# A change to a kernel

A Trainium2 kernel in raw Bass. Each change is traced through the code before it is run; then its result is given, and at the end why.

## The kernel

This version passes the check below. Parts that the changes do not touch are left out, as marked.

~~~python
from contextlib import ExitStack, contextmanager
import concourse.bass as bass
from concourse import mybir
F32 = mybir.dt.float32
BF16 = mybir.dt.bfloat16
I32 = mybir.dt.int32
ALU = mybir.AluOpType
ACT = mybir.ActivationFunctionType
AX = mybir.AxisListType
P = 128
BIG = 1.0e30
PART = 2
# ... lines 13 to 17 left out
def program(nc, x_in, src, dst, attr, etype, eweight, W1, b1, W2, b2, U1, c1, U2, c2, gW, gb, bn_g, bn_b,
            ln_g, ln_b, rel, qkv_w, qkv_b, out_w, out_b, out):
    N, D = x_in.shape
    E, A = attr.shape
    NREL = rel.shape[0]
    WN = 125
    NW = N // WN
    EJ = E // WN
# ... lines 26 to 28 left out
    T = -(-((E + NW * (P - 1)) // P) // PER_TURN) * PER_TURN
# ... lines 30 to 48 left out
            def sb(name, shape, dt=F32):
                return ctx.enter_context(nc.sbuf_tensor(f"{title}_{name}", shape, dt))
# ... lines 51 to 53 left out
    def pipeline(eng, steps):
        furthest = max(ahead for ahead, _ in steps)
        peeled = -(-furthest // PARTS)
        def straight(parts):
            for at in parts:
                for ahead, f in steps:
                    if 0 <= at + ahead < NQ:
                        f((at + ahead) // PARTS, (at + ahead) % PARTS)
        straight(range(-furthest, 0))
        with eng.Fori(0, TURNS - peeled) as g:
            for p in range(PARTS):
                for ahead, f in steps:
                    f(g + (p + ahead) // PARTS, (p + ahead) % PARTS)
        straight(range((TURNS - peeled) * PARTS, NQ))
    def split_parts(link, x, out3, part_f, rest):
# ... lines 69 to 72 left out
        link(v.tensor_tensor(rest, x, part_f, ALU.subtract))
# ... lines 74 to 76 left out
        link(v.tensor_tensor(rest[b[2], :], rest[b[2], :], part_f[b[2], :], ALU.subtract))
# ... lines 78 to 85 left out
    with outer:
        PS = outer.enter_context(nc.psum_tensor("PS", [P, 8 * 512], F32))
        def bank(b, parts, cols, at=0):
            return PS[0:parts, b * 512 + at:b * 512 + at + cols]
# ... lines 90 to 96 left out
        ident = keep("ident", [P, P])
# ... lines 98 to 103 left out
        iota = keep("iota", [P, P])
# ... lines 105 to 124 left out
        rows1 = keep("rows1", [1, 3, D])
        c1col = keep("c1col", [D, 1])
        vecs = keep("vecs", [WN, 6, D])
        qkvb = keep("qkvb", [1, 3 * D])
        with stage("places") as (sb, sem):
            raw = sb("raw", [P, 4, D])
            relraw = sb("relraw", [96, D])
# ... lines 132 to 138 stand in the diff
            TQ = T // 4
            tcol = sb("tcol", [TQ, 4])
            onehot = sb("onehot", [WN, NW, EJ], BF16)
            cum_all = sb("cum", [P, NW * EJ])
            cum = cum_all[0:WN, :]
            cumw = cum[:, :].rearrange("p (w j) -> p w j", j=EJ)
            kf = H[:, :, :].rearrange("p w d -> p (w d)")[:, 0:5 * EJ].rearrange("p (i j) -> p i j", i=5)
            ki = sb("ki", [WN, EJ], I32)
            place = sb("place", [WN, 2, EJ], I32)
            small = sb("small", [WN, 10, NW])
            smalli = sb("smalli", [WN, 2, NW], I32)
# ... lines 150 to 156 stand in the diff
            assert CHUNKS * RING == EJ and TQ <= P
            rowbuf = sb("rowbuf", [WN, RING, ROW])
            smallbuf = sb("smallbuf", [WN, RING, 5])
# ... lines 160 to 171 stand in the diff
            counted, summed = sem("counted"), sem("summed")
            wins, wins_out, wins_in = sem("wins"), sem("wins_out"), sem("wins_in")
            dve_link, placed = sem("dve_link"), sem("placed")
# ... lines 175 to 181 stand in the diff
                    sp.wait_ge(zero_ready, 1)
                    for i, a in enumerate((dst, src, etype)):
                        sp.dma_start(keys[:, i, :], a.rearrange("(p j) -> p j", p=WN)).then_inc(loaded, 16)
                    sp.dma_start(wts[:, :], eweight.rearrange("(p j) -> p j", p=WN)).then_inc(loaded, 16)
                    sp.wait_ge(zero_ready, 1)
                    z = zeros[:, :].unsqueeze(1).broadcast_to([P, T // ZT, ZT * ROW])
                    sp.dma_start(dst_rows.rearrange("(l g t) c -> l g (t c)", l=P, t=ZT), z).then_inc(zeroed, 16)
                    plain = [(X[:, :, :], by_window(x_in)), (W1a[:, :], W1[0:D, :]), (W1b[:, :], W1[D:D + A, :]),
                             (W2s[:, :], W2), (U1a[:, :], U1[0:D, :]), (U1b[:, :], U1[D:2 * D, :]), (U2s[:, :], U2),
                             (gWs[:, :], gW), (raw[:, 3, :], out_w),
                             (rows1[:, 0, :], b2.unsqueeze(0)), (rows1[:, 1, :], c2.unsqueeze(0)),
                             (rows1[:, 2, :], b1.unsqueeze(0)), (qkvb[:, :], qkv_b.unsqueeze(0)),
                             (c1col[:, :], c1.unsqueeze(1)),
                             (raw[:, 0:3, :], qkv_w.rearrange("(i p) d -> p i d", p=P))]
                    plain += [(relraw[32 * i:32 * i + NREL, :], rel) for i in range(3)]
                    plain += [(vecs[:, i, :], a.partition_broadcast(WN)) for i, a in enumerate((gb, bn_g, bn_b, ln_g, ln_b, out_b))]
                    for o, a in plain:
                        sp.dma_start(o, a).then_inc(weights_in, 16)
                    sp.wait_ge(wins, 2)
# ... lines 201 to 207 left out
                    def load(c):
                        for h, (lo, n) in enumerate(HALF):
                            if not isinstance(c, int):
                                sp.wait_ge(scattered[h], c * (16 * n))
                            sp.dma_start(rowbuf[:, lo:lo + n, 0:A], at[:, bass.ds(c * RING + lo, n), :]).then_inc(attr_in[h], 16)
# ... lines 213 to 215 left out
                    for h, (lo, n) in enumerate(HALF):
                        sp.wait_ge(scattered[h], 16 * n * CHUNKS)
                    sp.wait_ge(weights_in, 16 * len(plain))
                @block.gpsimd
                def _(pool):
                    pool.memset(ones[:, :], 1.0).then_inc(const_made, 1)
                    for t in (iota, iota1):
                        pool.iota(t[:, :], [[1, P]], base=0 if t is iota else 1, channel_multiplier=0,
                                  allow_small_or_imprecise_dtypes=True).then_inc(const_made, 1)
                    pool.iota(wcol[:, :], [[1, NW]], base=0, channel_multiplier=0,
                              allow_small_or_imprecise_dtypes=True).then_inc(const_made, 1)
                    pool.iota(tcol[:, :], [[1, 4]], base=0, channel_multiplier=4,
                              allow_small_or_imprecise_dtypes=True).then_inc(const_made, 1)
                    pool.iota(lane[:, :], [[0, 1]], base=0, channel_multiplier=1,
# ... lines 230 to 236 stand in the diff
                                       pattern=[[1, P]], channel_multiplier=-1).then_inc(consts, 1)
                    pool.wait_ge(zeroed, 16)
                    def send(c):
                        for h, (lo, n) in enumerate(HALF):
                            pool.wait_ge(staged, c * 2 + (h + 1))
                            pool.sem_inc(staged_seen, 1)
                            pool.wait_ge(attr_in[h], c * 16 + 16)
                            pool.sem_inc(staged_seen, 1)
                            for j in range(lo, lo + n):
                                pool.indirect_dma_start(
                                    out=dst_rows, in_=rowbuf[:, j, :], in_offset=None,
                                    out_offset=bass.IndirectOffsetOnAxis(ap=placebuf[:, j:j + 1], axis=0)
# ... lines 249 to 251 left out
                @block.scalar
                def _(act):
                    act.wait_ge(turned, 1)
                    act.copy(qkvT[:, :], bank(0, P, 3 * D)).then_inc(turned_out, 1)
                    act.copy(outT[:, :], bank(1, P, D)).then_inc(turned_out, 1)
                    act.wait_ge(placed, 1)
                    def put(c):
# ... lines 259 to 268 stand in the diff
                        put(c)
# ... lines 270 to 286 stand in the diff
                        for s in range(RING):
                            pe.wait_ge(spotted, c * RING + (s + 1))
                            spot = spots[:, s % SLOTS, :]
                            for i in range(3):
                                last = nc.tensor.matmul(bank(CODE_BANK[i], P, T), spot[:, T + i * P:T + (i + 1) * P],
                                                        spot[:, 0:T], start=False, stop=False)
                            last.then_inc(spots_used, 1)
                    for i in range(3):
                        last = nc.tensor.matmul(bank(CODE_BANK[i], P, T), zeros_b[:, 0:P], zeros_b[:, :], start=False, stop=True)
                    last.then_inc(decoded_in, 1)
                @block.vector
                def _(dve):
                    link = Chain(dve, dve_link)
                    v = nc.vector
                    v.memset(relraw[:, :], 0.0)
                    v.memset(zeros_b[:, :], 0.0)
                    v.memset(zeros[:, :], 0.0).then_inc(zero_ready, 1)
                    link(v.memset(meta[:, :, :], 0.0))
# ... lines 305 to 318 stand in the diff
                        for op, bound, sign in ((ALU.is_lt, 0.0, -1.0), (ALU.is_ge, float(WN), 1.0)):
                            link(v.tensor_scalar(fix, lo, bound, sign, op, ALU.mult))
                            link(v.tensor_tensor(hi, hi, fix, ALU.add))
                            link(v.scalar_tensor_tensor(out=lo, in0=fix, scalar=-float(WN), in1=lo, op0=ALU.mult, op1=ALU.add))
                        if k == 0:
                            link(v.tensor_scalar(meta[:, :, 1], lo, 1.0, None, ALU.add))
                        else:
                            link(v.tensor_scalar(fix, lo, 1.0, 32.0, ALU.add, ALU.mult))
                            link(v.tensor_copy(lo, keys[:, 2, :]))
                            link(v.tensor_tensor(fix, fix, lo, ALU.add))
                            link(v.tensor_copy(lo, keys[:, 0, :]))
                            link(v.scalar_tensor_tensor(out=fix, in0=fix, scalar=4096.0, in1=lo, op0=ALU.mult, op1=ALU.add))
# ... lines 331 to 339 stand in the diff
                        link(v.tensor_copy(ends, cumw[:, :, EJ - 1]))
                        link(v.tensor_copy(count[:, 0:1], ends[:, 0:1]))
                        v.tensor_tensor(count[:, 1:NW], ends[:, 1:NW], ends[:, 0:NW - 1], ALU.subtract).then_inc(counted, 1)
                        dve.wait_ge(summed, k + 1)
                        total = bank(4 + k, WN, NW)
                        link(v.tensor_scalar(smalli[:, 0, :], total, float(P - 1), None, ALU.add))
                        link(v.tensor_scalar(smalli[:, 1, :], smalli[:, 0, :], 7, None, ALU.arith_shift_right))
                        link(v.tensor_copy(tiles, smalli[:, 1, :]))
                        link(v.tensor_tensor_scan(tcum, tiles, tiles, 0.0, ALU.add, ALU.max))
                        if k == 0:
                            link(v.tensor_scalar(last_tile[:, :], tcum[0:1, :], -1.0, 0.0, ALU.add, ALU.max))
                        link(v.tensor_tensor(off, tcum, tiles, ALU.subtract))
                        link(v.tensor_scalar(off, off, float(P), -1.0, ALU.mult, ALU.add))
# ... lines 353 to 360 stand in the diff
                        link(v.tensor_copy(fix, place[:, k, :]))
                        link(v.scalar_tensor_tensor(out=lo, in0=fix, scalar=-float(P), in1=acc_place, op0=ALU.mult, op1=ALU.add))
# ... lines 363 to 388 stand in the diff
                    v.tensor_copy(ones_b[:, :], ones[:, :])
                    v.tensor_copy(ident_b[:, :], ident[:, :])
                    v.tensor_scalar(ident128[:, :], ident[:, :], float(P), None, ALU.mult)
                    v.tensor_scalar(lane_diag[:, :], ident[:, :], lane[:, 0:1], None, ALU.mult)
                    dve.wait_ge(weights_in, 16 * 24)
                    hi_, rest = relpart[:, 0, :], relpart[:, 1, :]
                    split_parts(link, relraw[:, :], relS, hi_, rest)
                    code, codei = cum_all[:, 0:T], cum_all[:, T:2 * T].bitcast(I32)
                    parti = cum_all[:, 2 * T:3 * T].bitcast(I32)
                    dve.wait_ge(decoded_in, 1)
                    link(v.tensor_copy(code, bank(CODE_BANK[2], P, T)))
                    for i, unit in ((1, 256.0), (0, 65536.0)):
                        link(v.scalar_tensor_tensor(out=code, in0=bank(CODE_BANK[i], P, T), scalar=unit, in1=code,
                                                    op0=ALU.mult, op1=ALU.add))
                    link(v.tensor_copy(codei, code))
                    for i, shift, mask in ((0, 0, 4095), (1, 12, 31), (2, 17, 127)):
                        link(v.tensor_scalar(parti, codei, shift, mask, ALU.arith_shift_right, ALU.bitwise_and))
# ... lines 406 to 411 left out
        def over_windows(col):
            return col.unsqueeze(2).broadcast_to([WN, NW, D])
        def over_nodes(row):
            return row.unsqueeze(1).broadcast_to([WN, NW, D])
        mean, var, std, rstd = (stat[:, i, :] for i in range(4, 8))
        def normalise(dve, link, squared, rooted, n, src_, eps=1e-5):
# ... lines 418 to 420 left out
            link(v.tensor_tensor(aux[:, :, :], src_, over_windows(mean), ALU.subtract))
# ... lines 422 to 434 left out
        def product(title, source, weight, bias, width, prepare, prepare_root, finish, store, at_end=None):
            with stage(title) as (sb, sem):
# ... lines 437 to 440 left out
                picked, turned, turned_out = sem("picked"), sem("turned"), sem("turned_out")
                mixed, finished, stored = sem("mixed"), sem("finished"), sem("stored")
                stride = 256 if width <= 256 else 512
                with nc.Block() as block:
                    @block.vector
                    def _(dve):
                        link = Chain(dve, link_sem)
                        prepare(dve, link, squared, rooted)
                        dve.sem_inc(ready, 1)
                        dve.sem_inc(finished, 1)
# ... lines 451 to 457 left out
                    def _(act):
                        prepare_root(act, squared, rooted)
                        act.wait_ge(ready, 1)
                        with act.Fori(0, NW // BATCH) as g:
                            act.wait_ge(turned, g + 1)
                            act.copy(st[:, :, :], source[:, bass.ds(g * BATCH, BATCH), :]).then_inc(picked, 1)
                            act.wait_ge(turned, g + 2)
                            act.wait_ge(mixed, g + 1)
                            act.copy(hT[:, :, :], banks(0, 256, BATCH, D, WN)).then_inc(turned_out, 1)
                    @block.tensor
                    def _(pe):
                        pe.sem_inc(turned, 1)
                        pe.sem_inc(mixed, 1)
                        with pe.Fori(0, NW // BATCH) as g:
# ... lines 472 to 474 left out
                            last.then_inc(turned, 1)
                            pe.wait_ge(turned_out, g + 1)
# ... lines 477 to 492 left out
        def edge_pass(kind, table, meta, off, name):
            with stage(name) as (sb, sem):
# ... lines 495 to 499 left out
                    S = sb("S", [P, PARTS, PART, WN])
# ... lines 501 to 505 left out
                s_ready, turned, turned_out, mixed, used = (sem("s_ready"), sem("turned"), sem("turned_out"),
# ... lines 507 to 567 left out
                with nc.Block() as block:
                    @block.gpsimd
                    def _(pool):
                        def gather(g, p):
                            pool.wait_ge(idx_ready, part(g, p) + 1)
                            pool.sem_inc(idx_seen, 1)
# ... lines 574 to 581 left out
                    def _(sp):
                        if kind == "mlp":
                            def fetch(g, p):
                                sp.wait_ge(turned, part(g, p) + 1)
# ... lines 586 to 588 left out
                        if kind == "score":
# ... lines 590 to 592 left out
                            for p in range(PARTS):
                                sp.sem_inc(stored[p], 16)
# ... lines 595 to 597 left out
                        if kind == "attend":
# ... lines 599 to 601 left out
                            pipeline(sp, [(0, fetch_v)])
                    @block.scalar
                    def _(act):
                        if kind != "gcn":
                            act.sem_inc(turned_out, 2)
                        act.sem_inc(made, MSGS)
                        if AHEAD:
                            act.sem_inc(meta_ready, PARTS)
                        if kind not in ("mlp", "attend"):
                            act.wait_ge(index_made, 1)
                        def pick(g, p):
# ... lines 613 to 615 left out
                            if kind == "mlp":
                                act.wait_ge(rows_in[p], g * 16 + 16)
                                act.copy(slot[:, p, :], rows[:, p, :, A]).then_inc(idx_ready, 1)
                            else:
                                act.copy(slot[:, p, :], index[:, tile(g, p)]).then_inc(idx_ready, 1)
                        def pick_meta(g, p):
                            act.wait_ge(released, part(g, p) + 1)
                            if kind == "gcn":
                                act.copy(lanes[:, p, :], meta[:, tile(g, p), 1])
                            m = rows[:, p, :, A:ROW] if kind == "mlp" else meta[:, tile(g, p), :]
                            act.copy(mslot[:, p, :, :], m).then_inc(meta_ready, 1)
                        def evacuate(g, p):
                            q = part(g, p)
                            parts = {"mlp": A, "rel": 96}.get(kind, WN)
                            act.wait_ge(turned, q + (1 + AHEAD))
                            act.wait_ge(mixed, q + 1)
                            act.copy(lt[0:parts, p % 2, :, :], turned_at(p, parts) if kind == "mlp" else turned_b(p, parts)).then_inc(turned_out, 1)
                        def relu(g, p):
# ... lines 634 to 637 left out
                            act.copy(hm[:, p % MSGS, :, D], mslot[:, p, :, 2]).then_inc(made, 1)
                        def exponent(g, p):
# ... lines 640 to 642 left out
                            nc.scalar.activation(hm[:, p % MSGS, :, D:D + HEADS], dsc[:, p % MSGS, :, :], ACT.Exp,
                                                 scale=float(HD) ** -0.5).then_inc(made, 1)
                        def copy_nodes(g, p):
                            act.wait_ge(s_ready, part(g, p) + 1)
                            act.wait_ge(turned, part(g, p) + 1)
                            act.copy(Sb[:, p, :, :], S[:, p, :, :]).then_inc(nodes_ready, 1)
                        def save_sorted(g, p):
                            act.wait_ge(mixed, part(g, p) + 3)
                            act.copy(tmeta[:, tile(g, p), :], mixed_at(p, P, 2)).then_inc(used, 1)
                        def pick_scores(g, p):
# ... lines 653 to 657 left out
                            t = bass.ds(n * G, G)
                            act.copy(dsel[:, s, 0, :, :], scores[:, t, :])
                            act.copy(dsel[:, s, 1, :, :], tmeta[:, t, 1].unsqueeze(2).broadcast_to([P, G, HEADS])).then_inc(picked, 1)
                        def evacuate_lanes(g, p):
                            if p % GROUP == GROUP - 1:
                                act.wait_ge(lanes_turned, group(g, p) + 1)
                                act.copy(dlT[:, p // GROUP, :], bank(0, R, P, P)).then_inc(dl_out, 1)
                        def evacuate_maxima(g, p):
                            if p % GROUP == GROUP - 1:
                                act.wait_ge(back, group(g, p) + 1)
                                act.wait_ge(kept, group(g, p) + 1)
                                act.copy(mrhs[:, p // GROUP, :, 0:HEADS],
                                         bank(1, P, R).rearrange("e (t h) -> e t h", t=G)).then_inc(back_out, 1)
                        if kind == "score":
                            act.wait_ge(cleared, 2)
                            act.sem_inc(back_out, 1)
                        if kind == "mlp":
                            pipeline(act, [(8, pick), (6, pick_meta), (4, evacuate), (2, relu)])
                        elif kind == "gcn":
                            act.sem_inc(used, PARTS)
                            pipeline(act, [(8, pick), (6, pick_meta), (2, save_sorted)])
                        elif kind == "score":
                            pipeline(act, [(18, pick), (16, pick_meta), (14, evacuate), (11, pick_scores), (9, evacuate_lanes),
                                           (6, evacuate_maxima)])
# ... lines 682 to 688 stand in the diff
                        if AHEAD:
                            pe.sem_inc(turned, PARTS)
                        if kind != "score":
                            pe.sem_inc(released, PARTS)
                        if kind == "rel":
                            pe.wait_ge(cleared, 1)
                        def turn(g, p):
                            q = part(g, p)
                            pe.wait_ge(turned_out, q + 1)
                            if kind == "mlp":
                                pe.wait_ge(rows_in[p], g * 16 + 16)
                                pe.sem_inc(pe_seen, 1)
                            else:
                                pe.wait_ge(nodes_ready if kind == "attend" else s_ready, q + 1)
                            for k in range(PART):
                                if kind == "mlp":
                                    last = nc.tensor.transpose(turned_at(p, A)[:, k, :], rows[:, p, k, 0:A], ident[:, :])
# ... lines 706 to 709 left out
                            last.then_inc(turned, 1)
                        def spread_keys(g, p):
                            pe.wait_ge(turned_out, part(g, p) + 1)
                            pe.wait_ge(meta_ready, part(g, p) + 1)
                            for k in range(PART):
                                o = turned_at(p, P)[:, k, :]
                                nc.tensor.matmul(o, lanes[:, p, k:k + 1].broadcast_to([P, P]), ident128[:, :], start=True, stop=False)
                                last = nc.tensor.matmul(o, ones_b[:, :], lane_diag[:, :], start=False, stop=True)
                            last.then_inc(turned, 1)
                        regs = [pe.alloc_register(f"{name}_pe_window{i}") for i in range(MSGS * PART)]
                        def mix(g, p):
                            q = part(g, p)
                            if kind in ("score", "attend") and p % MSGS == 0:
                                pe.load(regs, off[0:1, bass.ds(g * PER_TURN + p * PART, MSGS * PART)])
                            at = [pe.snap(regs[p % MSGS * PART + k], min_val=0, max_val=(NW - 1) * PITCH) for k in range(PART)] if kind in ("score", "attend") else None
                            pe.wait_ge(turned_out, q + 3)
                            pe.wait_ge(used, q + PARTS - 1)
                            for k in range(PART):
# ... lines 728 to 734 left out
                                elif kind == "score":
                                    for i in range(3):
                                        last = nc.tensor.matmul(mixed_at(p, P, D)[:, k, :], lhs[0:WN, :],
                                                                QM3[:, i, bass.ds(at[k], D)], start=(i == 0), stop=(i == 2))
                                else:
                                    last = nc.tensor.matmul(mixed_at(p, P, 3 * HEADS)[:, k, :], lhs[0:WN, :],
                                                            QM3[:, :, bass.ds(at[k] + D, HEADS)], start=True, stop=True)
                            last.then_inc(mixed, 1)
                        def total(g, p):
# ... lines 744 to 758 left out
                        def turn_scores(g, p):
# ... lines 760 to 763 left out
                            pe.sem_inc(pe_seen, 1)
                            pe.wait_ge(picked, n + 1)
                            pe.sem_inc(pe_seen, 1)
                            nc.tensor.transpose(bank(0, R, P), dsel[:, s, 0, :, :].rearrange("e t h -> e (t h)"), ident[:, :])
                            nc.tensor.transpose(bank(0, R, P, P), dsel[:, s, 1, :, :].rearrange("e t h -> e (t h)"),
                                                ident[:, :]).then_inc(lanes_turned, 1)
                        def turn_back(g, p):
# ... lines 771 to 774 left out
                            pe.sem_inc(pe_seen, 1)
                            pe.wait_ge(scanned, n + 2)
                            pe.sem_inc(pe_seen, 1)
                            nc.tensor.transpose(bank(1, P, R), best[:, s, :], ident[0:R, 0:R]).then_inc(back, 1)
# ... lines 779 to 782 left out
                            pe.wait_ge(runs_ready, part(g, p) + (1 + 2 * GROUP))
                            for i in range(p % GROUP * PART, (p % GROUP + 1) * PART):
                                last = nc.tensor.matmul(spread_at(p)[:, i * (HEADS + 1):(i + 1) * (HEADS + 1)], S8[:, s, i, :],
                                                        mrhs[:, s, i, :], start=True, stop=True)
                            last.then_inc(spread, 1)
                        if kind == "score":
                            pe.wait_ge(off_ready, 1)
# ... lines 790 to 796 stand in the diff
                        if kind not in ("mlp", "attend"):
                            v.tensor_copy(index[:, :], meta[:, :, 0]).then_inc(index_made, 1)
                        if kind == "score":
                            v.memset(first[:, :, :], 1.0).then_inc(cleared, 1)
                            v.memset(mrhs[:, :, :, :], 1.0).then_inc(cleared, 1)
                            v.tensor_copy(off_f[:, :], off[:, :]).then_inc(off_ready, 1)
                            dve.wait_ge(off_spread, 1)
                            link = Chain(dve, link2)
                            link(v.tensor_copy(window_of[:, :], bank(7, WN, T)))
# ... lines 806 to 808 left out
                            dve.sem_inc(kept, 2)
                            dve.sem_inc(runs_ready, 2 * GROUP)
                            dve.sem_inc(scanned, 1)
                        else:
                            v.memset(hm[:, :, :, :], 1.0).then_inc(cleared, 1)
                            v.memset(acc[:, :, :], 0.0).then_inc(cleared, 1)
                            dve.sem_inc(added, 4)
                        dve.wait_ge(cleared, 2)
                        if kind != "gcn":
                            dve.sem_inc(used, PARTS)
                        if kind == "gcn":
                            dve.sem_inc(turned_out, 2)
                        if kind == "score":
                            dve.sem_inc(released, PARTS)
                        if kind == "attend":
                            dve.sem_inc(msg_ready, PARTS)
                        def one_hot(g, p):
# ... lines 826 to 830 left out
                            if kind == "gcn":
                                for k in range(PART):
                                    last = v.tensor_scalar(S[:, p, k, :], iota1[:, 0:WN], mslot[:, p, k, 1:2],
                                                           mslot[:, p, k, 2:3], ALU.is_equal, ALU.mult)
                            else:
                                last = v.tensor_tensor((Sb if kind == "score" else S)[:, p, :, :], iota1[:, 0:WN].unsqueeze(1).broadcast_to([P, PART, WN]),
                                                       dl(p).unsqueeze(2).broadcast_to([P, PART, WN]), ALU.is_equal)
                            if kind == "rel":
                                last = v.tensor_tensor(toh[:, p, :, :].rearrange("e k (c r) -> e k c r", c=3),
                                                       iota[:, 0:32].unsqueeze(1).unsqueeze(1).broadcast_to([P, PART, 3, 32]),
                                                       mslot[:, p, :, 1:2].unsqueeze(2).broadcast_to([P, PART, 3, 32]), ALU.is_equal)
                            last.then_inc(s_ready, 1)
                        def sort_tile(g, p):
                            q = part(g, p)
                            dve.wait_ge(turned, q + 1)
# ... lines 846 to 851 left out
                            v.tensor_tensor(lt[:, p % 2, :, :], iota[:, :].unsqueeze(1).broadcast_to([P, PART, P]),
                                            rank[:, p % 2, :].unsqueeze(2).broadcast_to([P, PART, P]),
                                            ALU.is_equal).then_inc(turned_out, 1)
# ... lines 855 to 866 left out
                        def score(g, p):
# ... lines 868 to 872 left out
                            dve.sem_inc(product_done, 1)
# ... lines 874 to 876 left out
                        def join_greatest(g, p):
# ... lines 878 to 880 left out
                        def shift(g, p):
# ... lines 882 to 884 left out
                            v.tensor_tensor(dsc[:, p % MSGS, :, :], scores[:, tile(g, p), :], dmax[:, p % MSGS, :, :],
                                            ALU.subtract).then_inc(shifted, 1)
                        def weigh(g, p):
# ... lines 888 to 890 left out
                            for k in range(PART):
                                last = v.tensor_tensor(
                                    hm[:, p % MSGS, k, 0:D].rearrange("e (h d) -> e h d", h=HEADS),
                                    gbuf[:, p, k, :].rearrange("e (h d) -> e h d", h=HEADS),
                                    hm[:, p % MSGS, k, D:D + HEADS].unsqueeze(2).broadcast_to([P, HEADS, HD]), ALU.mult)
# ... lines 896 to 898 left out
                        def add_up(g, p):
                            q = part(g, p)
                            if p % MSGS == 0:
                                dve.load(regs, off[0:1, bass.ds(g * PER_TURN + p * PART, MSGS * PART)])
                                at[:] = [dve.snap(r, min_val=0, max_val=(NW - 1) * PITCH) for r in regs]
                            dve.wait_ge(released, q + PARTS + 1)
                            for k in range(PART):
                                dve.wait_ge(added, q * 2 + (k + 3))
                                a = acc[:, k, bass.ds(at[p % MSGS * PART + k], WIDTH)]
                                v.tensor_tensor(a, summed_at(p, WIDTH)[:, k, :], a, ALU.add).then_inc(added, 1)
                        def scan(g, p):
# ... lines 910 to 917 left out
                            v.tensor_tensor_scan(best[:, s, :], reset[:, s, :], bank(0, R, P), 0.0, ALU.add,
# ... lines 919 to 921 left out
                        def run_nodes(g, p):
                            s, t = p // GROUP, slice(p % GROUP * PART, (p % GROUP + 1) * PART)
                            v.tensor_tensor(S8[:, s, t, :], iota1[:, 0:WN].unsqueeze(1).broadcast_to([P, PART, WN]),
                                            dsel[:, s, 1, t, 0].unsqueeze(2).broadcast_to([P, PART, WN]),
                                            ALU.is_equal).then_inc(runs_ready, 1)
                        def keep_best(g, p):
# ... lines 928 to 932 left out
                            v.tensor_scalar(gap[:, s, :], m[:, HEADS, :], 1.0, -1.0, ALU.min, ALU.add).then_inc(gap_ready, 1)
                            dve.wait_ge(gap_ready, n + 1)
                            v.scalar_tensor_tensor(out=cand[:, :, bass.ds(n * G, G)],
                                                   in0=gap[:, s, :].unsqueeze(1).broadcast_to([WN, HEADS, G]),
                                                   scalar=BIG, in1=m[:, 0:HEADS, :], op0=ALU.mult, op1=ALU.add).then_inc(kept, 1)
                        pipeline(dve, {"mlp": [(5, one_hot), (2, add_gathered), (0, add_up)],
# ... lines 939 to 945 stand in the diff
                            greatest.n = 2
                            for h in range(HEADS):
                                greatest(v.tensor_tensor_scan(cand[:, h, :], window_reset[:, :], cand[:, h, :], 0.0, ALU.add, ALU.max))
                            with dve.Fori(0, NW // 5) as g:
                                dve.load(regs[0:5], last_tile[0:1, bass.ds(g * 5, 5)])
                                ends = [dve.snap(r, min_val=0, max_val=T - 1) for r in regs[0:5]]
                                for i in range(5):
                                    v.tensor_copy(qmw[:, bass.ds(g * 5 + i, 1), D:D + HEADS],
                                                  cand[:, :, bass.ds(ends[i], 1)].rearrange("p h t -> p t h")).then_inc(gap_ready, 1)
# ... lines 955 to 958 left out
        product("rows0", H, W1a[:, :], rows1[:, 2, :], D, first_norm, lambda act, s, r: root(act, s, r, 1),
                lambda g, rows, _: nc.vector.tensor_copy(aux[:, bass.ds(g * BATCH, BATCH), :], rows),
                lambda _: [(by_window(tab_p), aux[:, :, :])])
        edge_pass("mlp", tab_p, None, off_d, "layer0")
        with stage("update0") as (sb, sem):
# ... lines 964 to 967 left out
            agg_ready, st_ready, turned, a_out, h_out = (sem("agg_ready"), sem("st_ready"), sem("turned"), sem("a_out"),
# ... lines 969 to 972 left out
            with nc.Block() as block:
                @block.vector
                def _(dve):
                    v = nc.vector
                    v.tensor_scalar(dmeta[:, 0:T, 3], dmeta[:, 0:T, 1], float(P), lane[:, 0:1], ALU.mult, ALU.add).then_inc(keyed, 1)
                    dve.sem_inc(added, 1)
                    with dve.Fori(0, NW // BATCH) as g:
                        w = bass.ds(g * BATCH, BATCH)
# ... lines 981 to 984 left out
                        dve.wait_ge(turned, g + 1)
# ... lines 986 to 989 left out
                def _(act):
                    with act.Fori(0, NW // BATCH) as g:
                        act.wait_ge(added, g + 1)
                        act.copy(st[:, :, :], H[:, bass.ds(g * BATCH, BATCH), :]).then_inc(st_ready, 1)
                        act.wait_ge(turned, g + 1)
                        act.copy(aT[:, :, :], banks(0, 256, BATCH, D, WN)).then_inc(a_out, 1)
                        act.copy(cT[:, :, :], banks(6, 128, BATCH, 1, WN)).then_inc(a_out, 1)
                        act.wait_ge(mixed2, g + 1)
                        act.copy(aT[:, :, :], banks(0, 256, BATCH, D, WN)).then_inc(mixed2_out, 1)
# ... lines 999 to 1001 left out
                def _(pe):
                    with pe.Fori(0, NW // BATCH) as g:
                        pe.wait_ge(agg_ready, g + 1)
                        pe.wait_ge(st_ready, g + 1)
                        for i in range(BATCH):
                            nc.tensor.transpose(bank(0, D, WN, i * 256), agg[:, i, 0:D], ident[0:WN, 0:WN])
                            nc.tensor.transpose(bank(3, D, WN, i * 256), st[:, i, :], ident[0:WN, 0:WN])
                            last = nc.tensor.transpose(bank(6, 1, WN, i * 128), agg[:, i, D + 1:D + 2], ident[0:WN, 0:WN])
                        last.then_inc(turned, 1)
                        pe.wait_ge(a_out, g * 2 + 2)
                        for i in range(BATCH):
                            nc.tensor.matmul(bank(0, D, WN, i * 256), W2s[:, :], aT[:, i, :], start=True, stop=False)
                            last = nc.tensor.matmul(bank(0, D, WN, i * 256), rows1[:, 0, :], cT[:, i, :], start=False, stop=True)
# ... lines 1015 to 1017 left out
                        for i in range(BATCH):
                            nc.tensor.matmul(bank(3, D, WN, i * 256), U1a[:, :], hT[:, i, :], start=True, stop=False)
                            last = nc.tensor.matmul(bank(3, D, WN, i * 256), U1b[:, :], aT[:, i, :], start=False, stop=True)
                        last.then_inc(mixed1, 1)
                        pe.wait_ge(relu_out, g + 1)
                        for i in range(BATCH):
                            nc.tensor.matmul(bank(0, WN, D, i * 256), uT[:, i, :], U2s[:, :], start=True, stop=False)
# ... lines 1025 to 1040 left out
        with stage("update1") as (sb, sem):
            link_sem, squared, rooted, summed = sem("link"), sem("squared"), sem("rooted"), sem("summed")
            elu_in, elu_out, col_in, stored, done = sem("elu_in"), sem("elu_out"), sem("col_in"), sem("stored"), sem("done")
            brow = sb("brow", [WN, 4, D])
            with nc.Block() as block:
                @block.vector
                def _(dve):
# ... lines 1048 to 1063 left out
                    v.tensor_scalar(brow[:, 1, :], bank(1, WN, D), 1.0 / N, 1e-5, ALU.mult, ALU.add).then_inc(squared, 1)
# ... lines 1065 to 1076 left out
                    dve.sem_inc(done, 1)
# ... lines 1078 to 1097 left out
        def hop_end(title, last_hop, table_out):
            with stage(title) as (sb, sem):
                link_sem, squared, rooted, stored, done = sem("link"), sem("squared"), sem("rooted"), sem("stored"), sem("done")
                with nc.Block() as block:
                    @block.vector
                    def _(dve):
# ... lines 1104 to 1117 left out
                        dve.sem_inc(done, 1)
# ... lines 1119 to 1185 left out
~~~

## The check

Each version is built for the chip and then run in the instruction-level simulator with its race detector on. The run must end, and the outputs must be finite and agree with the reference within bounds. A version can fail by a data race, a semaphore race, a deadlock, NaN or inf, wrong values, a read of memory that it has not written, or a refusal by the build. The simulator fills memory that was never written with NaN and refuses most reads of bytes that still belong to an earlier tile. The race detector takes semaphore waits and drains, with what follows from them, as order. Queue order serves between TensorE's matmuls and transposes, except in the row-tile case below; on another engine it does not order a compute instruction's write after an earlier compute instruction's read, whatever the distance. It also counts as data races, when nothing orders them, two engines on one PSUM bank and 32-partition quadrant, reads included; two matmuls from different row tiles of one tiling mode into one bank and quadrant; and two Pool instructions in which different Q7 cores both read or both write the same 16 partitions, the cores being counted from each operand's start partition. A wait on an engine's compute instruction covers its earlier compute instructions. Most reads of SBUF or PSUM bytes last written under another tensor's name are refused, padding included.

## Change 1, to the kernel above

~~~diff
--- before.py
+++ after.py
@@ -132,7 +132,7 @@
             relpart = sb("relpart", [96, 2, D])
             keys = sb("keys", [WN, 3, EJ], I32)
             wts = sb("wts", [WN, EJ])
-            ZT = 8
+            ZT = 4
             zeros = sb("zeros", [P, ZT * ROW])
             lower = sb("lower", [P, P])
             wcol = sb("wcol", [WN, NW])
@@ -150,7 +150,8 @@
             wcmp = sb("wcmp", [TQ, 4, NW])
             wval = sb("wval", [TQ, 4])
             wvali = sb("wvali", [TQ, 2, 4], I32)
-            meta = sb("meta", [WN, EJ, 9])
+            meta = sb("meta", [WN, EJ, 4])
+            codes = sb("codes", [WN, EJ, 5])
             RING = 17
             HALF = [(0, 9), (9, 8)]
             CHUNKS = EJ // RING
@@ -160,12 +161,14 @@
             placebuf = sb("placebuf", [WN, RING], I32)
             tiles_b = sb("tiles_b", [WN, T], BF16)
             zeros_b = sb("zeros_b", [WN, T], BF16)
+            iota_b = sb("iota_b", [WN, P], BF16)
+            hi_b = sb("hi_b", [WN, EJ], BF16)
             SLOTS = HALF[0][1]
             LAG = HALF[1][1]
             CODE = T + 3 * P
             assert T <= 512 and SLOTS * CODE <= NW * EJ and NREL <= 32 and N <= 4096
             spots = onehot[:, :, :].rearrange("p w j -> p (w j)")[:, 0:SLOTS * CODE].rearrange("p (s c) -> p s c", c=CODE)
-            CODE_BANK = (6, 7, 0)
+            CODE_BANK = (6, 7, 2)
             loaded, zero_ready, zeroed = sem("loaded"), sem("zero_ready"), sem("zeroed")
             const_made, consts = sem("const_made"), sem("consts")
             weights_in, turned, turned_out = sem("weights_in"), sem("turned"), sem("turned_out")
@@ -175,7 +178,7 @@
             attr_in = [sem(f"attr_in{h}") for h in range(2)]
             scattered = [sem(f"scattered{h}") for h in range(2)]
             staged, staged_seen = sem("staged"), sem("staged_seen")
-            spotted, spots_used, decoded_in = sem("spotted"), sem("spots_used"), sem("decoded_in")
+            codes_in, spotted, spots_used, decoded_in = sem("codes_in"), sem("spotted"), sem("spots_used"), sem("decoded_in")
             with nc.Block() as block:
                 @block.sync
                 def _(sp):
@@ -230,7 +233,9 @@
                               allow_small_or_imprecise_dtypes=True).then_inc(const_made, 1)
                     pool.iota(tiles_b[:, :], [[1, T]], base=-(T // 2), channel_multiplier=0,
                               allow_small_or_imprecise_dtypes=True).then_inc(const_made, 1)
-                    pool.wait_ge(const_made, 7)
+                    pool.iota(iota_b[:, :], [[1, P]], base=0, channel_multiplier=0,
+                              allow_small_or_imprecise_dtypes=True).then_inc(const_made, 1)
+                    pool.wait_ge(const_made, 8)
                     pool.affine_select(out=ident[:, :], in_=ones[:, :], compare_op=ALU.is_equal, fill=0.0, base=0,
                                        pattern=[[-1, P]], channel_multiplier=1).then_inc(consts, 1)
                     pool.affine_select(out=lower[:, :], in_=ones[:, :], compare_op=ALU.is_gt, fill=0.0, base=0,
@@ -259,10 +264,8 @@
                         for h, (lo, n) in enumerate(HALF):
                             if not isinstance(c, int):
                                 act.wait_ge(scattered[h], c * (16 * n))
-                                act.wait_ge(spotted, c * RING + (lo + n - RING))
                             j = bass.ds(c * RING + lo, n)
                             act.copy(rowbuf[:, lo:lo + n, A:ROW], meta[:, j, 0:4])
-                            act.copy(smallbuf[:, lo:lo + n, :], meta[:, j, 4:9])
                             act.copy(placebuf[:, lo:lo + n], place[:, 0, j]).then_inc(staged, 1)
                     put(0)
                     with act.Fori(1, CHUNKS) as c:
@@ -270,17 +273,17 @@
                 @block.tensor
                 def _(pe):
                     pe.wait_ge(consts, 2)
-                    pe.wait_ge(weights_in, 16 * 24)
-                    for i in range(3):
-                        nc.tensor.transpose(bank(0, P, D, i * D), raw[:, i, :], ident[:, :])
-                    nc.tensor.transpose(bank(1, P, D), raw[:, 3, :], ident[:, :]).then_inc(turned, 1)
                     for k in range(2):
+                        if k == 1:
+                            pe.wait_ge(weights_in, 16 * 24)
+                            for i in range(3):
+                                nc.tensor.transpose(bank(0, P, D, i * D), raw[:, i, :], ident[:, :])
+                            nc.tensor.transpose(bank(1, P, D), raw[:, 3, :], ident[:, :]).then_inc(turned, 1)
                         pe.wait_ge(counted, k + 1)
                         nc.tensor.matmul(bank(2 + k, WN, NW), lower[0:WN, 0:WN], small[:, 1, :], start=True, stop=True)
                         nc.tensor.matmul(bank(4 + k, P, NW), ones[0:WN, :], small[:, 1, :], start=True,
                                          stop=True).then_inc(summed, 1)
-                    pe.wait_ge(turned_out, 2)
-                    pe.wait_ge(placed, 1)
+                    pe.wait_ge(placed, 2)
                     for i in range(3):
                         nc.tensor.matmul(bank(CODE_BANK[i], P, T), zeros_b[:, 0:P], zeros_b[:, :], start=True, stop=False)
                     with pe.Fori(0, CHUNKS) as c:
@@ -305,14 +308,13 @@
                     for m in (dmeta, smeta, tmeta):
                         link(v.memset(m[:, T:T + PER_TURN, :], 0.0))
                     link(v.memset(smeta[:, 0:T, 3], 0.0))
-                    dve.wait_ge(const_made, 7)
+                    dve.wait_ge(const_made, 8)
                     dve.wait_ge(loaded, 64)
+                    link(v.tensor_copy(meta[:, :, 0], keys[:, 1, :]))
                     link(v.tensor_copy(meta[:, :, 2], wts[:, :]))
                     kv, hi, lo, fix, acc_place = (kf[:, i, :] for i in range(5))
                     for k in range(2):
                         link(v.tensor_copy(kv, keys[:, k, :]))
-                        if k == 1:
-                            link(v.tensor_copy(meta[:, :, 0], kv))
                         link(v.tensor_scalar(ki[:, :], kv, 1.0 / WN, None, ALU.mult))
                         link(v.tensor_copy(hi, ki[:, :]))
                         link(v.scalar_tensor_tensor(out=lo, in0=hi, scalar=-float(WN), in1=kv, op0=ALU.mult, op1=ALU.add))
@@ -331,9 +333,11 @@
                             link(v.tensor_copy(place[:, 1, :], fix))
                             for i, (shift, mask) in enumerate(((16, 255), (8, 255), (0, 255))):
                                 link(v.tensor_scalar(ki[:, :], place[:, 1, :], shift, mask, ALU.arith_shift_right, ALU.bitwise_and))
-                                link(v.tensor_copy(meta[:, :, 6 + i], ki[:, :]))
-                        link(v.tensor_tensor(onehot[:, :, :], hi.unsqueeze(1).broadcast_to([WN, NW, EJ]),
-                                             wcol[:, :].unsqueeze(2).broadcast_to([WN, NW, EJ]), ALU.is_equal))
+                                link(v.tensor_copy(codes[:, :, 2 + i], ki[:, :]))
+                        link(v.tensor_copy(hi_b[:, :], hi))
+                        for w in range(NW):
+                            last = v.tensor_scalar(onehot[:, w, :], hi_b[:, :], wcol[:, w:w + 1], None, ALU.is_equal)
+                        link(last)
                         flat = onehot[:, :, :].rearrange("p w j -> p (w j)")
                         link(v.tensor_tensor_scan(cum[:, :], flat, flat, 0.0, ALU.add, ALU.max))
                         ends, count, tiles, tcum, off = (small[:, i, :] for i in range(5))
@@ -353,8 +357,10 @@
                         link(v.tensor_tensor(off, off, bank(2 + k, WN, NW), ALU.add))
                         link(v.tensor_tensor(off, off, ends, ALU.subtract))
                         link(v.tensor_tensor(off, off, count, ALU.add))
-                        link(v.tensor_tensor(cumw, cumw, off.unsqueeze(2).broadcast_to([WN, NW, EJ]), ALU.add))
-                        link(v.tensor_tensor(cumw, cumw, onehot[:, :, :], ALU.mult))
+                        for w in range(NW):
+                            last = v.scalar_tensor_tensor(out=cumw[:, w, :], in0=cumw[:, w, :], scalar=off[:, w:w + 1],
+                                                          in1=onehot[:, w, :], op0=ALU.add, op1=ALU.mult)
+                        link(last)
                         link(v.tensor_reduce(acc_place, cumw.rearrange("p w j -> p j w"), AX.X, ALU.add))
                         link(v.tensor_copy(ki[:, :], acc_place))
                         link(v.tensor_scalar(place[:, k, :], ki[:, :], 7, None, ALU.arith_shift_right))
@@ -363,26 +369,27 @@
                         if k == 0:
                             link(v.scalar_tensor_tensor(out=place[:, 0, :], in0=lo, scalar=float(T), in1=fix, op0=ALU.mult,
                                                         op1=ALU.add))
+                            dve.sem_inc(placed, 1)
                         else:
-                            link(v.tensor_copy(meta[:, :, 5], lo))
-                            link(v.tensor_scalar(meta[:, :, 4], fix, float(T // 2), None, ALU.subtract))
+                            link(v.tensor_copy(codes[:, :, 1], lo))
+                            link(v.tensor_scalar(codes[:, :, 0], fix, float(T // 2), None, ALU.subtract))
+                            dve.sem_inc(placed, 1)
                         link(v.tensor_tensor(wcmp[:, :, :], tcum[0:TQ, :].unsqueeze(1).broadcast_to([TQ, 4, NW]),
                                              tcol[:, :].unsqueeze(2).broadcast_to([TQ, 4, NW]), ALU.is_le))
                         link(v.tensor_reduce(wval[:, :], wcmp[:, :, :], AX.X, ALU.add))
                         v.tensor_scalar(wvali[:, k, :], wval[:, :], float(NW - 1), float(PITCH), ALU.min,
                                         ALU.mult).then_inc(wins, 1)
-                    dve.wait_ge(wins, 2)
-                    dve.sem_inc(placed, 1)
                     dve.sem_inc(spots_used, LAG)
                     with dve.Fori(0, CHUNKS) as c:
                         for h, (lo_, n) in enumerate(HALF):
-                            dve.wait_ge(staged, c * 2 + (h + 1))
+                            v.tensor_copy(smallbuf[:, lo_:lo_ + n, :], codes[:, bass.ds(c * RING + lo_, n), :]).then_inc(codes_in, 1)
+                            dve.wait_ge(codes_in, c * 2 + (h + 1))
                             for s in range(lo_, lo_ + n):
                                 dve.wait_ge(spots_used, c * RING + (s + 1))
                                 spot = spots[:, s % SLOTS, :]
                                 v.tensor_scalar(spot[:, 0:T], tiles_b[:, :], smallbuf[:, s, 0:1], None, ALU.is_equal)
                                 for i in range(3):
-                                    last = v.tensor_scalar(spot[:, T + i * P:T + (i + 1) * P], iota[0:WN, :], smallbuf[:, s, 1:2],
+                                    last = v.tensor_scalar(spot[:, T + i * P:T + (i + 1) * P], iota_b[:, :], smallbuf[:, s, 1:2],
                                                            smallbuf[:, s, 2 + i:3 + i], ALU.is_equal, ALU.mult)
                                 last.then_inc(spotted, 1)
                     dve.wait_ge(consts, 2)
@@ -682,7 +689,7 @@
                         elif kind == "rel":
                             pipeline(act, [(8, pick), (6, pick_meta), (4, evacuate)])
                         else:
-                            pipeline(act, [(10, pick_meta), (8, copy_nodes), (7, evacuate), (4, exponent)])
+                            pipeline(act, [(9, pick_meta), (7, copy_nodes), (6, evacuate), (3, exponent)])
                     @block.tensor
                     def _(pe):
                         pe.sem_inc(mixed, 2)
@@ -790,7 +797,7 @@
                             nc.tensor.matmul(bank(7, WN, T), ones[0:1, 0:WN], off_f[:, :], start=True, stop=True).then_inc(off_spread, 1)
                         pipeline(pe, {"mlp": [(4, turn), (3, mix), (1, total)], "rel": [(4, turn), (3, mix), (1, total)],
                                       "gcn": [(4, spread_keys), (2, mix), (1, total)], "score": [(14, turn), (13, mix), (10, turn_scores), (7, turn_back), (1, spread_maxima)],
-                                      "attend": [(7, turn), (6, mix), (1, total)]}[kind])
+                                      "attend": [(6, turn), (5, mix), (1, total)]}[kind])
                     @block.vector
                     def _(dve):
                         v = nc.vector
@@ -939,7 +946,7 @@
                                        "gcn": [(5, one_hot), (3, sort_tile), (0, add_up)],
                                        "rel": [(5, one_hot), (2, times_relation), (0, add_up)],
                                        "score": [(15, one_hot), (12, score), (8, scan), (3, run_nodes), (0, keep_best)],
-                                       "attend": [(9, one_hot), (5, join_greatest), (4, shift), (2, weigh), (0, add_up)]}[kind])
+                                       "attend": [(8, one_hot), (4, join_greatest), (3, shift), (2, weigh), (0, add_up)]}[kind])
                         if kind == "score":
                             dve.wait_ge(kept, GROUPS + 2)
                             greatest = Chain(dve, cleared)
~~~

### Trace

1. The hunks in order.
   - `ZT` goes 8 → 4, so `zeros` halves.
   - `meta` [WN, EJ, 9] splits into `meta` (4 columns) and `codes` (5 columns).
   - `iota_b` and `hi_b` (BF16) are new. `CODE_BANK` goes (6,7,0) → (6,7,2).
   - Semaphore `codes_in` is new.
   - Pool gains one iota, and `const_made` waits become 8.
   - ACT `put` loses the `spotted` wait and the `smallbuf` copy.
   - PE: the weight transposes (banks 0, 1) move into k == 1. The `turned_out` wait goes, and `placed` is awaited at 2.
   - DVE: `meta[:, :, 0]` is filled early, `onehot` and `cumw` are built per window, and `placed` is incremented in both k passes. The `wins` wait goes, and DVE fills `smallbuf` itself.
   - "attend": upstream steps on ACT, PE and DVE run one part less ahead.

2. `ZT`. The zeroing uses `"(l g t) c -> l g (t c)"` with t=ZT. T was divisible by 8 under the passing code, so 4 divides it. The source [P, T // 4, 4*ROW] covers the same bytes. With T ≤ 512 there are at most 128·128 = 16384 runs, 1024 per DMA engine, far under the 65,535 per-engine limit in the Trainium skill's page on DMA. Closed.

3. Space. `meta` plus `codes` equals the old `meta`. Added: 256 bytes and 2·EJ bytes. Removed: 16·ROW bytes. EJ and A are not printed, so no total can be formed; growth is a few hundred bytes at most for plausible sizes.

4. Are all columns of the split buffers written? `meta` is memset whole. Column 0 comes from `keys[:, 1, :]` (src, the value `kv` held at k == 1), column 2 from `wts`, column 1 at k == 0, and column 3 stays 0. `codes` columns 2, 3, 4 are written in the i loop, 1 from `lo`, and 0 from `fix` minus T//2. The readers use `smallbuf` 0 for tile, 1 for lane and 2+i for the code byte, which matches the old order 4, 5, 6+i.

5. Constants. Increments of `const_made`: ones, iota, iota1, wcol, tcol, lane, tiles_b, iota_b = 8. Both waits say 8. `iota_b` holds 0..127 and `hi_b` holds window numbers below NW (N ≤ 4096, WN = 125, so at most 32); both are exact in BF16. All Pool outputs start at partition 0, so each core keeps its own partitions.

6. ACT now starts after `placed` ≥ 1, during DVE's k == 1. Does DVE then write what ACT reads? ACT reads `meta[:, j, 0:4]` and `place[:, 0, j]`. The k == 1 pass writes `place[:, 1, :]`, `codes`, `ki`, `small`, `onehot`, `cum` and `kf`; its old `meta[:, :, 0]` copy is deleted. No overlap.
   `dve.sem_inc(placed, 1)` is a sequencer increment, so it needs completion before it. The body of `Chain` is left out. But `link(v.tensor_copy(count[:, 0:1], ...))` is followed directly by plain instructions that read linked results, so `link` must wait after the instruction. Closed, and both `placed` increments come from DVE in order.

7. PE order. k=0: `counted` ≥ 1, then matmuls into banks 2 and 4. k=1: `weights_in` ≥ 384 (plain is 15+3+6 = 24), transposes into banks 0 and 1, then `counted` ≥ 2 and banks 3 and 5. SP issues those weights before its `wins` wait, so nothing circles. ACT waits `turned` before `placed`, and PE reaches `turned` without ACT. While DVE reads banks 4 and 2 of k=0, PE touches only 0 and 1; banks 3 and 5 wait for `counted` ≥ 2.

8. Bank 2 as code bank. The last DVE read is `bank(2 + k, WN, NW)` at k=0, linked. PE writes it after `placed` ≥ 2, later. ACT's reads of banks 0 and 1 may now overlap code matmuls, but those go to 6, 7 and 2. Dropping `turned_out` ≥ 2 is therefore harmless. The opening `start=True` matmul covers P partitions and T columns, clearing the bits as the Trainium skill's PSUM page requires. The final DVE read follows `decoded_in`.

9. Per-window `onehot`. Each `v.tensor_scalar(onehot[:, w, :], hi_b[:, :], wcol[:, w:w + 1], ...)` writes a disjoint slice, and `link(last)` covers the earlier ones. `hi_b` is rewritten at k=1 after linked work. In `cumw`, (cumw + off)·onehot equals the two old operations. Input and output are the same addresses in lockstep, `off` is linked, and operands all start at partition 0.

10. `smallbuf` reuse on DVE: is the write in trip c after the reads of trip c-1? Queue order does not suffice.
    - Half 0 writes rows 0..8, read by s=0..8 of the previous trip. Before it, DVE waited `codes_in` ≥ (c-1)*2+2, incremented by a DVE instruction issued after those reads, so they are covered.
    - Half 1 writes rows 9..16. DVE has waited `codes_in` ≥ c*2+1, whose instruction follows the reads s=9..16.
    - c=0 waits 1 then 2; the last trip waits 2·CHUNKS-1 then 2·CHUNKS.
    The RAW is closed by each wait. ACT no longer touches the buffer, so its dropped `spotted` wait has no other job: `rowbuf` and `placebuf` are guarded by `scattered`.

11. `spots` aliases `onehot`. The last `onehot` read is linked. With LAG 8, the wait `c * RING + (s + 1)` means PE finished index q-8. The shortest slot distance is 8 (s=9 in slot 0, then s=0 of the next trip). Exact fit, unchanged.

12. Removed `wins` wait. At k=1 `wval` is rewritten after many linked instructions following the k=0 reader. After k=1 nothing rewrites `wval` or `wvali` in the printed lines, and SP waits `wins` ≥ 2.

13. "attend" cycle test, tick t.
    - ACT: pick_meta t+9, nodes t+7, evacuate t+6, exponent t+3. PE: turn t+6, mix t+5, total t+1. DVE: one_hot t+8, join t+4, shift t+3, weigh t+2, add_up t.
    - turn(t+6) needs nodes from ACT t-1. evacuate(t+6) needs turn of PE t. mix(t+5) needs evacuate of ACT t-1. join(t+4) needs mix of PE t-1.
    - exponent(t+3) needs shift of DVE t, and weigh(t+2) needs exponent of ACT t-1. total(t+1) needs weigh of DVE t-1, and add_up(t) needs total of PE t-1. No cycle.
    - Slot-release waits on `released` now ask for older parts relative to the tick, which is easier.
    Several wait lines (640-642, 744-758, 878-890) are left out.

14. Register loads in `mix` occur at `p % MSGS == 0`. Starting the loop at a part that is not a multiple of `MSGS` would land mid-group; with `MSGS` = 5, part 5 does not. Registers keep their values over the back-edge, each call snaps afresh, and "score" starts at 13 with the same code. The straight prologue loads part 0 first. Closed.

15. Weighing. No fault was found. The riskiest new access is DVE's own rewrite of `smallbuf`, closed by `dve.wait_ge(codes_in, c * 2 + (h + 1))`. What remains is the unprinted space total and the unprinted attend waits. The forecast is a pass.

Verdict before the run: it passes the check (chance of passing: 87 in 100).

### Result

The version passed the check.

## Why change 1 passed

A near version failed with a data race:

~~~text
RaceCondition: Single-core race (core 0)
WRITE(places_meta) without proper synchronization with prior op READ(places_meta) which is Activation instruction #3, but this WRITE is only synchronized with Activation instructions through #0.
Prior Instruction I-218 : ACT TensorCopy wait:S[places_placed]>=1 out=[dt.float32@places_rowbuf_set+64:[[1156, 125], [68, 9], [1, 4]]] in=[dt.float32@places_meta_set:[[3825, 125], [9, 9], [1, 4]]] 
Current Instruction I-538 : DVE TensorCopy wait:S[places_dve_link]>=42 out=[dt.float32@places_meta_set:[[3825, 125], [9, 425]]] in=[dt.float32@H_set:[[3200, 125], [1, 425]]]  update:S[places_dve_link]++1
~~~

From that version to this one (the hunks that bear on the fault; 3 others are left out):

~~~diff
--- before.py
+++ after.py
@@ -151,5 +151,6 @@
             wval = sb("wval", [TQ, 4])
             wvali = sb("wvali", [TQ, 2, 4], I32)
-            meta = sb("meta", [WN, EJ, 9])
+            meta = sb("meta", [WN, EJ, 4])
+            codes = sb("codes", [WN, EJ, 5])
             RING = 17
             HALF = [(0, 9), (9, 8)]
@@ -310,10 +311,9 @@
                     dve.wait_ge(const_made, 8)
                     dve.wait_ge(loaded, 64)
+                    link(v.tensor_copy(meta[:, :, 0], keys[:, 1, :]))
                     link(v.tensor_copy(meta[:, :, 2], wts[:, :]))
                     kv, hi, lo, fix, acc_place = (kf[:, i, :] for i in range(5))
                     for k in range(2):
                         link(v.tensor_copy(kv, keys[:, k, :]))
-                        if k == 1:
-                            link(v.tensor_copy(meta[:, :, 0], kv))
                         link(v.tensor_scalar(ki[:, :], kv, 1.0 / WN, None, ALU.mult))
                         link(v.tensor_copy(hi, ki[:, :]))
~~~

The easiest place to break was the early start of ACT. `placed` is now incremented once inside k == 0, so `put(0)` copies `meta[:, j, 0:4]` into `rowbuf` while DVE runs its k == 1 pass.

Nothing makes DVE wait for that copy, so k == 1 must not write those columns. `link(v.tensor_copy(meta[:, :, 0], keys[:, 1, :]))` keeps this right by filling column 0 before the loop, hence before the first `placed` increment. The semaphore then orders ACT's read after it.

The near version kept `if k == 1:` with `link(v.tensor_copy(meta[:, :, 0], kv))`. Its message names that pair. I-218 is the ACT copy of 9 rows of 4 columns after `places_placed` ≥ 1. I-538 is the DVE copy of 425 elements from `H_set` (where `kv` lives) at stride 9 into `meta`. DVE was ordered only through ACT instruction #0, while the read is #3.

The deciding rule is the check's, shown by the message: a write needs a wait that covers another engine's earlier read. The Trainium skill's overview also calls unsynchronised access to one memory a real hazard.

The later code columns now go to `codes`, so k == 1 writes nothing in `meta`. The ACT copy in the message reads only columns 0 to 3, so the early column 0 copy alone likely cures the named pair (not run).

On a chip. No chip run of this version is shown, and a pass in the simulator leaves that open.

The trace in hindsight. Step 6 decided it: it lists the k == 1 writes against ACT's reads and notes "its old `meta[:, :, 0]` copy is deleted". Its list omits `hi_b`, `smalli`, `wcmp`, `wval` and `wvali`, none of which ACT reads in `put`.

Step 6's example does not show that `link` waits after its instruction, because the plain instruction after the `count[:, 0:1]` copy reads `ends`, linked one instruction earlier; the plain write of `wvali`, which reads `wval` straight after its `link`, is the better evidence. The 24 loads, 8 constants and slot distance 8 recount correctly. The pass settles for the check the space total left open in step 3, the unprinted attend waits in step 13 and the body of `Chain` in step 6; I-538's wait and `++1` on `places_dve_link` fit a chained instruction. Step 14's "Registers keep their values over the back-edge" was a guess without a printed line. Step 15 ranked the `smallbuf` rewrite as riskiest, though the near version broke at step 6's place.

To carry over. When a semaphore increment is moved earlier so that another engine starts reading sooner, list every later write of the producing engine to the buffers read, and check that each is moved before the increment, goes elsewhere or waits for the reader.
